# First contraction chunk of the batch-0 query projection: fp32 matmuls read directly from the load ring, with reordered opening passes and a new ring-release semaphore

A Trainium2 kernel in raw Bass, reviewed for correctness before it was run.

## The reference

~~~python
import numpy as np
import jax
import jax.numpy as jnp
def _softmax(x, axis=-1):
    return jax.nn.softmax(x, axis=axis)
def _gelu(x):
    return jax.nn.gelu(x, approximate=True)
def _silu(x):
    return jax.nn.silu(x)
def _sigmoid(x):
    return jax.nn.sigmoid(x)
def _layernorm(x, axis=-1, eps=1e-05):
    m = jnp.mean(x, axis=axis, keepdims=True)
    v = jnp.var(x, axis=axis, keepdims=True)
    return (x - m) / jnp.sqrt(v + eps)
def _scatter_add(tgt, idx, src, axis=0):
    return tgt.at[idx].add(src)
def _segment_sum(src, seg, n):
    return jax.ops.segment_sum(src, seg, n)
kernel_name = 'mk_xattn_seq_d1_seqx_r4_473709'
def setup_inputs(seed: int=0):
    np.random.seed(seed)
    _w = jnp.asarray
    def _rec_inputs():
        import jax
        import jax.numpy as jnp
        _rk = jax.random.key(seed)
        x = -0.000125 + 0.9999 * jax.random.normal(jax.random.fold_in(_rk, 1), (2, 512, 512), jnp.float32)
        _lenS = 512 - jax.random.randint(jax.random.fold_in(_rk, 7), (2,), 0, max(1, 512 // 4) + 1, jnp.int32)
        _lenS2 = 1024 - jax.random.randint(jax.random.fold_in(_rk, 8), (2,), 0, max(1, 1024 // 4) + 1, jnp.int32)
        _ctx_1024P = jax.random.normal(jax.random.fold_in(_rk, 11), (2, 16, 256), jnp.float32)
        _ctx_1024c = jax.random.dirichlet(jax.random.fold_in(_rk, 511), 0.3 * jnp.ones((16,), jnp.float32), (2, 1024))
        _ctx_1024t = jnp.einsum('bsk,bkd->bsd', _ctx_1024c, _ctx_1024P)
        _ctx_1024t = _ctx_1024t * jax.lax.rsqrt(jnp.mean(jnp.square(_ctx_1024t)) + 1e-12) * 0.953939
        ctx_1024 = 4.13588e-05 + 0.999923 * (_ctx_1024t + 0.3 * jax.random.normal(jax.random.fold_in(_rk, 611), (2, 1024, 256), jnp.float32))
        return (x, ctx_1024)
    x, ctx_1024 = _rec_inputs()
    def _L0_xattn_setup():
        import jax, jax.numpy as jnp
        import numpy as np
        EPS = 1e-06
        def _rmsnorm(x, w):
            var = jnp.mean(jnp.square(x), axis=-1, keepdims=True)
            return x * jax.lax.rsqrt(var + EPS) * w
        key = jax.random.key(seed)
        ks = jax.random.split(key, 6)
        B, N, M = (4, 1024, 512)
        d_model, memory_dim = (512, 256)
        hidden_states = jax.random.normal(ks[0], (B, N, d_model), dtype=jnp.float32)
        memory = jax.random.normal(ks[1], (B, M, memory_dim), dtype=jnp.float32)
        W_mem = jax.random.normal(ks[2], (d_model, memory_dim), dtype=jnp.float32) / np.sqrt(memory_dim)
        W_gate = jax.random.normal(ks[3], (d_model, 2 * d_model), dtype=jnp.float32) / np.sqrt(2 * d_model)
        b_gate = jax.random.normal(ks[4], (d_model,), dtype=jnp.float32) * 0.01
        norm_w = jnp.ones((d_model,), dtype=jnp.float32)
        return {'hidden_states': hidden_states, 'memory': memory, 'W_mem': W_mem, 'W_gate': W_gate, 'b_gate': b_gate, 'norm_w': norm_w}
    _L0_xattn_all = _L0_xattn_setup()
    _L0_xattn_in = {k: v for k, v in _L0_xattn_all.items() if k in ('W_mem', 'W_gate', 'b_gate', 'norm_w')}
    del _L0_xattn_all
    return {'x': x, 'ctx_1024': ctx_1024, 'L0_xattn_W_mem': _L0_xattn_in['W_mem'], 'L0_xattn_W_gate': _L0_xattn_in['W_gate'], 'L0_xattn_b_gate': _L0_xattn_in['b_gate'], 'L0_xattn_norm_w': _L0_xattn_in['norm_w']}
def reference(x, ctx_1024, L0_xattn_W_mem, L0_xattn_W_gate, L0_xattn_b_gate, L0_xattn_norm_w):
    import jax
    import jax.numpy as jnp
    def _L0_xattn_ref(hidden_states, memory, W_mem, W_gate, b_gate, norm_w):
        import jax, jax.numpy as jnp
        import numpy as np
        EPS = 1e-06
        def _rmsnorm(x, w):
            var = jnp.mean(jnp.square(x), axis=-1, keepdims=True)
            return x * jax.lax.rsqrt(var + EPS) * w
        D = hidden_states.shape[-1]
        memory_proj = jnp.einsum('bme,de->bmd', memory, W_mem)
        scores = jnp.einsum('bnd,bmd->bnm', hidden_states, memory_proj) / jnp.sqrt(jnp.float32(D))
        attn = jax.nn.softmax(scores, axis=-1)
        memory_context = jnp.einsum('bnm,bmd->bnd', attn, memory_proj)
        gate_input = jnp.concatenate([hidden_states, memory_context], axis=-1)
        gate = jax.nn.sigmoid(jnp.einsum('bnf,df->bnd', gate_input, W_gate) + b_gate)
        fused = hidden_states + gate * memory_context
        return _rmsnorm(fused, norm_w)
    x = _L0_xattn_ref(x, ctx_1024, L0_xattn_W_mem, L0_xattn_W_gate, L0_xattn_b_gate, L0_xattn_norm_w)
    return x
_drawn_inputs = setup_inputs
def setup_inputs(seed=0):
    import zlib
    import numpy as np
    out = dict(_drawn_inputs(seed))
    spreads = {'L0_xattn_norm_w': (1.0, 0.2)}
    factors = {'L0_xattn_b_gate': 53.777}
    for name, (base, spread) in spreads.items():
        noise = np.random.default_rng([zlib.crc32(name.encode()), seed]).standard_normal(out[name].shape)
        drawn = base * np.exp(spread * noise) if base else spread * noise
        out[name] = jnp.asarray(drawn.astype(out[name].dtype))
    for name, factor in factors.items():
        out[name] = (out[name] * factor).astype(out[name].dtype)
    return out
~~~

## The kernel before

This version passed the check below.

~~~python
import concourse.bass as bass
from concourse import mybir
from contextlib import ExitStack
def xattn_kernel(nc, xT, ctxT, ctxN, w_mem, w_memT, w_gateT, x_rows, b_gate, norm_w, out):
    f32 = mybir.dt.float32
    f32r = mybir.dt.float32r
    ALU = mybir.AluOpType
    ACT = mybir.ActivationFunctionType
    AXIS = mybir.AxisListType
    P = 128
    B, _, KD, N = xT.shape
    KE, M = ctxT.shape[2:]
    KM = M // P
    D, E = KD * P, KE * P
    T = N // P
    BANK = 512
    SCALE = float(D) ** -0.5
    EPS = 1e-6
    RING = 10
    WARM = 35
    PAIRS = 3
    PROBS = 3
    assert N == BANK and D == BANK and M == 2 * BANK and KE == 2 and T == 4
    ctx = ExitStack()
    with ctx:
        def sb(name, shape, dt=f32):
            return ctx.enter_context(nc.sbuf_tensor(name, shape, dt))
        def pair(name, shape):
            return sb(name + "_hi", shape, f32r), sb(name + "_lo", shape, f32r)
        def sem(name):
            return ctx.enter_context(nc.semaphore(name))
        xT_s = pair("xT", [P, B, KD, N])
        ctxT_s = pair("ctxT", [P, KE, M])
        ctxN_s = pair("ctxN", [P, KM, E])
        wm_s = pair("wm", [P, KE, KD, P])
        wmT_s = pair("wmT", [P, KE, D])
        wgT_s = pair("wgT", [P, 2 * KD, D])
        qT_s = pair("qT", [P, KE, N])
        pT_s = pair("pT", [P, KM, N])
        aT_s = [w[:, KD:KD + KE] for w in wgT_s]
        wcT_s = [w[:].rearrange("p c k n -> p c (k n)") for w in wm_s]
        ring = sb("ring", [P, RING, BANK])
        QUAD = 32
        NQ = P // QUAD
        squares_of = [ring[:, 2 * n:2 * n + 2].rearrange("p a n -> p (a n)") for n in range(2)]
        placed = [ring[:, 2 * n:2 * n + 2].rearrange("p a n -> p (a n)") for n in range(2, 4)]
        passage = [nc.dram_tensor(f"passage{t}", [P, M], f32).ap() for t in range(T)]
        probs = sb("probs", [P, PROBS, M])
        ident = sb("ident", [P, P])
        warm = sb("warm", [P, P], mybir.dt.bfloat16)
        one = sb("one", [P, 1])
        table = sb("table", [P, 1])
        bias = sb("bias", [P, D])
        gain = sb("gain", [P, D])
        xr = sb("xr", [P, 2, D])
        gate = sb("gate", [P, 2, 1 + D])
        squares = sb("squares", [P, 1 + D])
        res = sb("res", [P, 2, D])
        neg_max = sb("neg_max", [P, B * T])
        row_sum = sb("row_sum", [P, B * T])
        inv_sum = sb("inv_sum", [P, B * T])
        mean_sq = sb("mean_sq", [P, B * T])
        left_sq = sb("left_sq", [P, 1])
        rstd = sb("rstd", [P, B * T])
        neg_half = sb("neg_half", [P, 1])
        wide = ctx.enter_context(nc.psum_tensor("wide", [P, PAIRS, 2, BANK], f32))
        acc = ctx.enter_context(nc.psum_tensor("acc", [P, 2, BANK], f32))
        blocks = []
        index_of = {}
        def block(key, src, operand, *place):
            hi, lo = (o[(slice(None), *place)] for o in operand)
            index_of[key] = len(blocks)
            blocks.append((src, hi, lo, key))
        def wm_block(c, half):
            ks = slice(half * KD // 2, (half + 1) * KD // 2)
            block(("wm", c, half), w_mem[:, c, ks], wm_s, c, ks)
        def xT_block(b, k):
            block(("xT", b, k), xT[b, :, k], xT_s, b, k)
        def ctxT_block(b, c, h):
            cols = slice(h * BANK, (h + 1) * BANK)
            block(("ctxT", b, c, h), ctxT[b, :, c, cols], ctxT_s, c, cols)
        def ctxN_block(b, j):
            rows = slice(2 * j, 2 * j + 2)
            block(("ctxN", b, j), ctxN[b, :, rows], ctxN_s, rows)
        def wgT_block(k):
            block(("wgT", k), w_gateT[:, k], wgT_s, k)
        wm_block(0, 0)
        xT_block(0, 0)
        wm_block(1, 0)
        xT_block(0, 1)
        wm_block(0, 1)
        xT_block(0, 2)
        wm_block(1, 1)
        xT_block(0, 3)
        for c in range(KE):
            for h in range(2):
                ctxT_block(0, c, h)
        for k in range(KD):
            xT_block(1, k)
        for k in range(KD, 2 * KD):
            wgT_block(k)
        for j in range(KM // 2):
            ctxN_block(0, j)
        for h in range(2):
            for c in range(KE):
                ctxT_block(1, c, h)
        for k in range(KD):
            wgT_block(k)
        for c in range(KE):
            block(("wmT", c), w_memT[:, c], wmT_s, c)
        for j in range(KM // 2):
            ctxN_block(1, j)
        NB = len(blocks)
        LAST = B * T - 1
        HALVES = (slice(0, D // 2), slice(D // 2, D))
        def slot(i):
            hi = blocks[i][1]
            if len(hi.shape) == 2:
                return ring[:, i % RING, 0:hi.shape[1]]
            a, c = hi.shape[1:]
            return ring[:, i % RING, 0:a * c].rearrange("p (a c) -> p a c", a=a)
        FIRST_ON_POOL = 28
        BY_ACT = (index_of["xT", 0, 0], index_of["xT", 0, 1])
        dve_lo = list(range(FIRST_ON_POOL))
        pool_lo = list(range(FIRST_ON_POOL, NB))
        loaded = [sem(f"loaded{i}") for i in range(NB)]
        vec_loaded = sem("vec_loaded")
        x_loaded = [sem(f"x_loaded{i}") for i in range(2)]
        stored = [sem(f"stored{i}") for i in range(2)]
        warm_set, one_set, neg_half_set = sem("warm_set"), sem("one_set"), sem("neg_half_set")
        eps_set = sem("eps_set")
        ones_set, ident_set = sem("ones_set"), sem("ident_set")
        act_ready = sem("act_ready")
        hi_act, lo_dve, lo_pool = sem("hi_act"), sem("lo_dve"), sem("lo_pool")
        q_sum, scores_sum, wc_sum, a_sum = sem("q_sum"), sem("scores_sum"), sem("wc_sum"), sem("a_sum")
        ga_sum, mc_sum = sem("ga_sum"), sem("mc_sum")
        ga_half, mc_half = sem("ga_half"), sem("mc_half")
        arg_half, tanh_half = sem("arg_half"), sem("tanh_half")
        turned, squared_up = sem("turned"), sem("squared_up")
        sent = [sem(f"sent{n}") for n in range(2)]
        landed = [sem(f"landed{n}") for n in range(2)]
        q_hi, q_lo = sem("q_hi"), sem("q_lo")
        maxed, exped, summed = sem("maxed"), sem("exped"), sem("summed")
        inv_done, normed = sem("inv_done"), sem("normed")
        pT_hi, pT_lo = sem("pT_hi"), sem("pT_lo")
        wc_hi, wc_lo = sem("wc_hi"), sem("wc_lo")
        a_hi, a_lo = sem("a_hi"), sem("a_lo")
        arg_done, tanh_done = sem("arg_done"), sem("tanh_done")
        gated, fused = sem("gated"), sem("fused")
        gated_half, fused_half = sem("gated_half"), sem("fused_half")
        squared, left_squared = sem("squared"), sem("left_squared")
        rstd_done, res_done = sem("rstd_done"), sem("res_done")
        last_gained, last_left, last_right = sem("last_gained"), sem("last_left"), sem("last_right")
        stored_left, stored_right = sem("stored_left"), sem("stored_right")
        def nth_tile(b, t):
            return T * b + t + 1
        def nth_chunk(b, c):
            return KE * b + c + 1
        uses = [("scores", 0), ("scores", 1), ("scores", 2), ("turn", 0), ("scores", 3), ("turn", 1),
                ("turn", 2), ("wc", 0), ("turn", 3)]
        uses += [("scores", 4), ("scores", 5), ("gate", 0), ("scores", 6), ("gate", 1), ("scores", 7)]
        uses += [("gate", j) for j in range(2, B * T)]
        def banks(kind, j):
            return uses.index((kind, j)) % PAIRS
        def wait_banks(eng, kind, j):
            n = uses.index((kind, j)) - PAIRS
            if n < 0:
                return
            kind, i = uses[n]
            if kind == "scores":
                eng.wait_ge(exped, i + 1)
            elif kind == "turn":
                eng.wait_ge(pT_lo, i + 1)
            elif kind == "wc":
                eng.wait_ge(wc_lo, KE)
            else:
                eng.wait_ge(gated, i + 1)
        def wait_hi(eng, i):
            eng.wait_ge(hi_act, i + 1)
        def wait_lo(eng, i):
            if i < FIRST_ON_POOL:
                eng.wait_ge(lo_dve, dve_lo.index(i) + 1)
            else:
                eng.wait_ge(lo_pool, pool_lo.index(i) + 1)
        def wait_place(eng, key):
            if key[0:2] == ("ctxT", 1):
                eng.wait_ge(scores_sum, T)
            if key[0:2] == ("ctxN", 1):
                eng.wait_ge(a_sum, nth_chunk(0, KE - 1))
        def by_quarter(operand, t):
            rows = operand[:, :, t * P:(t + 1) * P]
            return rows.rearrange("p k (q n) -> p q k n", q=NQ)
        def from_quarters(t):
            return placed[t % 2].rearrange("p (q k n) -> p q k n", q=NQ, k=KM)
        block_ctx = ctx.enter_context(nc.Block())
        @block_ctx.sync
        def _(sp):
            def load_x(j):
                sp.dma_start(xr[:, j % 2], x_rows[j]).then_inc(x_loaded[j % 2], 16)
            for i, (src, _, _, key) in enumerate(blocks):
                if i in BY_ACT:
                    continue
                if i >= RING:
                    wait_hi(sp, i - RING)
                    wait_lo(sp, i - RING)
                sp.dma_start(slot(i), src).then_inc(loaded[i], 16)
                if key == ("ctxT", 1, KE - 1, 1):
                    sp.dma_start(bias[:], b_gate.partition_broadcast(P)).then_inc(vec_loaded, 16)
                    sp.dma_start(gain[:], norm_w.partition_broadcast(P)).then_inc(vec_loaded, 16)
                    load_x(0)
                    load_x(1)
            def next_x(j):
                sp.wait_ge(fused, j - 1)
                load_x(j)
            def store(j):
                sp.wait_ge(res_done, j + 1)
                sp.dma_start(out[j], res[:, j % 2]).then_inc(stored[j % 2], 16)
            def send(t):
                sp.wait_ge(squared_up, t + 1)
                sp.dma_start(passage[t], squares_of[t % 2]).then_inc(sent[t % 2], 16)
            def fetch(t):
                if t < 2:
                    wait_lo(sp, NB - 1)
                else:
                    sp.wait_ge(pT_lo, T + t - 1)
                sp.wait_ge(sent[t % 2], 16 * (t // 2 + 1))
                quarters = passage[t].rearrange("(q j) (r f) -> r j q f", q=NQ, r=NQ)
                for r in range(NQ):
                    sp.dma_start(placed[t % 2][r * QUAD:(r + 1) * QUAD].rearrange("j (q f) -> j q f", q=NQ),
                                 quarters[r]).then_inc(landed[t % 2], 16)
            send(0)
            fetch(0)
            send(1)
            fetch(1)
            next_x(2)
            store(0)
            send(2)
            fetch(2)
            next_x(3)
            store(1)
            send(3)
            fetch(3)
            next_x(4)
            store(2)
            for j in range(3, LAST):
                if j + 2 < B * T:
                    next_x(j + 2)
                store(j)
            sp.wait_ge(last_left, 1)
            sp.dma_start(out[LAST, :, HALVES[0]], res[:, LAST % 2, HALVES[0]]).then_inc(stored_left, 16)
            for j, done in enumerate(stored):
                sp.wait_ge(done, 16 * (B * T // 2 - j))
            sp.wait_ge(stored_left, 16)
            sp.wait_ge(stored_right, 16)
        @block_ctx.gpsimd
        def _(pool):
            nc.gpsimd.memset(neg_half[:], -0.5).then_inc(neg_half_set, 1)
            nc.gpsimd.memset(ident[:], 1.0).then_inc(ones_set, 1)
            pool.wait_ge(ones_set, 1)
            nc.gpsimd.affine_select(ident[:], ident[:], [[-1, P]], ALU.is_equal, 0.0, base=0,
                                    channel_multiplier=1).then_inc(ident_set, 1)
            def split_lo(i):
                _, hi, lo, key = blocks[i]
                wait_hi(pool, i)
                wait_place(pool, key)
                nc.gpsimd.tensor_tensor(lo, slot(i), hi.bitcast(f32), ALU.subtract).then_inc(lo_pool, 1)
            def norm_factor(j):
                pool.wait_ge(squared, j + 1)
                col = slice(j, j + 1)
                nc.gpsimd.tensor_tensor(rstd[:, col], mean_sq[:, col], neg_half[:], ALU.pow)\
                    .then_inc(rstd_done, 1)
            for i in pool_lo:
                split_lo(i)
            pool.wait_ge(neg_half_set, 1)
            for j in range(B * T):
                norm_factor(j)
        @block_ctx.scalar
        def _(act):
            for i in BY_ACT:
                nc.scalar.dma_start(slot(i), blocks[i][0]).then_inc(loaded[i], 16)
            act.wait_ge(one_set, 1)
            nc.scalar.activation(table[:], one[:], ACT.Exp).then_inc(act_ready, 1)
            def split_hi(*ids):
                for i in ids:
                    _, hi, _, key = blocks[i]
                    act.wait_ge(loaded[i], 16)
                    wait_place(act, key)
                    nc.scalar.activation(hi, slot(i), ACT.Copy).then_inc(hi_act, 1)
            def query_hi(b, c):
                act.wait_ge(q_sum, nth_chunk(b, c))
                if b:
                    act.wait_ge(scores_sum, T)
                nc.scalar.activation(qT_s[0][:, c], acc[:, c], ACT.Copy, scale=SCALE).then_inc(q_hi, 1)
            def exponentials(j):
                act.wait_ge(maxed, j + 1)
                if j - PROBS >= T:
                    act.wait_ge(squared_up, j - PROBS - T + 1)
                elif j >= PROBS:
                    act.wait_ge(turned, j - PROBS + 1)
                nc.scalar.activation(probs[:, j % PROBS].rearrange("p (h m) -> p h m", h=2),
                                     wide[:, banks("scores", j)], ACT.Exp, bias=neg_max[:, j:j + 1],
                                     accum_out=row_sum[:, j:j + 1]).then_inc(exped, 1)
            def placed_hi(t):
                act.wait_ge(landed[t % 2], 16 * NQ * (t // 2 + 1))
                if t == 0:
                    act.wait_ge(a_sum, nth_chunk(0, KE - 1))
                nc.scalar.activation(by_quarter(pT_s[0], t), from_quarters(t), ACT.Copy).then_inc(pT_hi, 1)
            def turned_hi(j):
                act.wait_ge(turned, j + 1)
                rows = slice(j % T * P, (j % T + 1) * P)
                nc.scalar.activation(pT_s[0][:, :, rows],
                                     wide[:, banks("turn", j)].rearrange("p h (k n) -> p (h k) n", n=P),
                                     ACT.Copy).then_inc(pT_hi, 1)
            def weight_hi(c):
                act.wait_ge(wc_sum, c + 1)
                nc.scalar.activation(wcT_s[0][:, c], wide[:, banks("wc", 0), c], ACT.Copy).then_inc(wc_hi, 1)
            def attended_hi(b, c):
                act.wait_ge(a_sum, nth_chunk(b, c))
                if b:
                    act.wait_ge(mc_sum, nth_tile(b - 1, T - 1))
                nc.scalar.activation(aT_s[0][:, c], acc[:, c], ACT.Copy).then_inc(a_hi, 1)
            def gate_tanh(j):
                act.wait_ge(arg_done, j + 1)
                nc.scalar.activation(gate[:, j % 2, 1:], gate[:, j % 2, 1:], ACT.Tanh, scale=0.5)\
                    .then_inc(tanh_done, 1)
            def mean_square(j):
                act.wait_ge(fused, j + 1)
                if j == 0:
                    act.wait_ge(eps_set, 1)
                nc.scalar.activation(squares[:], gate[:, j % 2], ACT.Square, scale=SCALE,
                                     accum_out=mean_sq[:, j:j + 1]).then_inc(squared, 1)
            split_hi(0, 1, 2, 3, 4, 5, 6, 7, 8, 9)
            query_hi(0, 0)
            split_hi(10)
            query_hi(0, 1)
            split_hi(11, 12, 13)
            exponentials(0)
            split_hi(14, 15)
            exponentials(1)
            split_hi(16)
            exponentials(2)
            turned_hi(0)
            split_hi(17, 18)
            turned_hi(1)
            exponentials(3)
            query_hi(1, 0)
            split_hi(19)
            query_hi(1, 1)
            turned_hi(2)
            split_hi(20, 21)
            weight_hi(0)
            turned_hi(3)
            split_hi(22, 23)
            weight_hi(1)
            split_hi(*range(24, 34))
            attended_hi(0, 0)
            attended_hi(0, 1)
            split_hi(*range(34, NB))
            exponentials(4)
            exponentials(5)
            gate_tanh(0)
            placed_hi(0)
            mean_square(0)
            exponentials(6)
            gate_tanh(1)
            placed_hi(1)
            mean_square(1)
            exponentials(7)
            gate_tanh(2)
            mean_square(2)
            placed_hi(2)
            gate_tanh(3)
            placed_hi(3)
            mean_square(3)
            for c in range(KE):
                attended_hi(1, c)
            for j in range(T, LAST):
                gate_tanh(j)
                mean_square(j)
            for h, cols in enumerate(HALVES):
                half = gate[:, LAST % 2, 1:][:, cols]
                act.wait_ge(arg_half, h + 1)
                nc.scalar.activation(half, half, ACT.Tanh, scale=0.5).then_inc(tanh_half, 1)
            act.wait_ge(squared, LAST)
            act.wait_ge(fused_half, 1)
            left = slice(0, 1 + HALVES[0].stop)
            nc.scalar.activation(squares[:, left], gate[:, LAST % 2, left], ACT.Square,
                                 scale=SCALE, accum_out=left_sq[:]).then_inc(left_squared, 1)
            right = res[:, LAST % 2, HALVES[1]]
            act.wait_ge(last_gained, 2)
            act.wait_ge(rstd_done, LAST + 1)
            nc.scalar.activation(right, right, ACT.Copy, scale=rstd[:, LAST:]).then_inc(last_right, 1)
            act.wait_ge(last_right, 1)
            nc.scalar.dma_start(out[LAST, :, HALVES[1]], right).then_inc(stored_right, 16)
        @block_ctx.vector
        def _(dve):
            nc.vector.memset(warm[:].bitcast(mybir.dt.uint32), 0).then_inc(warm_set, 1)
            nc.vector.memset(one[:], 1.0).then_inc(one_set, 1)
            nc.vector.memset(gate[:, :, 0:1], (EPS * D) ** 0.5).then_inc(eps_set, 1)
            def split_lo(*ids):
                for i in ids:
                    _, hi, lo, key = blocks[i]
                    wait_hi(dve, i)
                    wait_place(dve, key)
                    nc.vector.tensor_tensor(lo, slot(i), hi.bitcast(f32), ALU.subtract).then_inc(lo_dve, 1)
            def query_lo(b, c):
                dve.wait_ge(q_hi, nth_chunk(b, c))
                nc.vector.scalar_tensor_tensor(out=qT_s[1][:, c], in0=acc[:, c], scalar=SCALE,
                                               in1=qT_s[0][:, c].bitcast(f32), op0=ALU.mult,
                                               op1=ALU.subtract).then_inc(q_lo, 1)
            def row_max(j):
                dve.wait_ge(scores_sum, j + 1)
                nc.vector.reduce_max(neg_max[:, j:j + 1], wide[:, banks("scores", j)], AXIS.XY,
                                     negate=True).then_inc(maxed, 1)
            def normalize(j):
                dve.wait_ge(exped, j + 1)
                nc.vector.reciprocal(inv_sum[:, j:j + 1], row_sum[:, j:j + 1]).then_inc(inv_done, 1)
                dve.wait_ge(inv_done, j + 1)
                nc.vector.tensor_scalar(probs[:, j % PROBS], probs[:, j % PROBS], inv_sum[:, j:j + 1], None,
                                        ALU.mult).then_inc(normed, 1)
            def square_up(t):
                dve.wait_ge(normed, T + t + 1)
                if t < 2:
                    wait_lo(dve, NB - 7 + 2 * t)
                    wait_hi(dve, NB - 7 + 2 * t)
                else:
                    dve.wait_ge(sent[t % 2], 16 * (t // 2))
                nc.vector.transpose(squares_of[t % 2].rearrange("p (r k n) -> p k r n", r=NQ, k=KM),
                                    probs[:, (T + t) % PROBS].rearrange("p (k r n) -> p k r n", r=NQ, k=KM))\
                    .then_inc(squared_up, 1)
            def placed_lo(t):
                dve.wait_ge(pT_hi, T + t + 1)
                nc.vector.tensor_tensor(by_quarter(pT_s[1], t), from_quarters(t),
                                        by_quarter(pT_s[0], t).bitcast(f32), ALU.subtract).then_inc(pT_lo, 1)
            def turned_lo(j):
                dve.wait_ge(pT_hi, j + 1)
                rows = slice(j % T * P, (j % T + 1) * P)
                nc.vector.tensor_tensor(pT_s[1][:, :, rows],
                                        wide[:, banks("turn", j)].rearrange("p h (k n) -> p (h k) n", n=P),
                                        pT_s[0][:, :, rows].bitcast(f32), ALU.subtract).then_inc(pT_lo, 1)
            def weight_lo(c):
                dve.wait_ge(wc_hi, c + 1)
                nc.vector.tensor_tensor(wcT_s[1][:, c], wide[:, banks("wc", 0), c],
                                        wcT_s[0][:, c].bitcast(f32), ALU.subtract).then_inc(wc_lo, 1)
            def attended_lo(b, c):
                dve.wait_ge(a_hi, nth_chunk(b, c))
                nc.vector.tensor_tensor(aT_s[1][:, c], acc[:, c], aT_s[0][:, c].bitcast(f32),
                                        ALU.subtract).then_inc(a_lo, 1)
            def gate_arg(j):
                if j == 0:
                    dve.wait_ge(vec_loaded, 32)
                dve.wait_ge(ga_sum, j + 1)
                if j >= 2:
                    dve.wait_ge(squared, j - 1)
                    dve.wait_ge(res_done, j - 1)
                nc.vector.tensor_tensor(gate[:, j % 2, 1:], wide[:, banks("gate", j), 0], bias[:], ALU.add)\
                    .then_inc(arg_done, 1)
            def gated_context(j):
                dve.wait_ge(tanh_done, j + 1)
                dve.wait_ge(mc_sum, j + 1)
                nc.vector.scalar_tensor_tensor(out=gate[:, j % 2, 1:], in0=gate[:, j % 2, 1:], scalar=1.0,
                                               in1=wide[:, banks("gate", j), 1], op0=ALU.add,
                                               op1=ALU.mult).then_inc(gated, 1)
            def fuse(j):
                dve.wait_ge(gated, j + 1)
                dve.wait_ge(x_loaded[j % 2], 16 * (j // 2 + 1))
                nc.vector.scalar_tensor_tensor(out=gate[:, j % 2, 1:], in0=gate[:, j % 2, 1:],
                                               scalar=0.5, in1=xr[:, j % 2],
                                               op0=ALU.mult, op1=ALU.add).then_inc(fused, 1)
            def finish(j):
                dve.wait_ge(rstd_done, j + 1)
                if j >= 2:
                    dve.wait_ge(stored[j % 2], 16 * (j // 2))
                nc.vector.scalar_tensor_tensor(out=res[:, j % 2], in0=gate[:, j % 2, 1:],
                                               scalar=rstd[:, j:j + 1], in1=gain[:],
                                               op0=ALU.mult, op1=ALU.mult).then_inc(res_done, 1)
            def finish_last():
                n = LAST % 2
                row = gate[:, n, 1:]
                for i, cols in enumerate(HALVES):
                    dve.wait_ge(ga_half, i + 1)
                    if i == 0:
                        dve.wait_ge(squared, LAST - 1)
                        dve.wait_ge(res_done, LAST - 1)
                    nc.vector.tensor_tensor(row[:, cols], wide[:, banks("gate", LAST), i, cols],
                                            bias[:, cols], ALU.add).then_inc(arg_half, 1)
                finish(LAST - 1)
                dve.wait_ge(x_loaded[n], 16 * (LAST // 2 + 1))
                for i, cols in enumerate(HALVES):
                    dve.wait_ge(tanh_half, i + 1)
                    dve.wait_ge(mc_half, i + 1)
                    nc.vector.scalar_tensor_tensor(out=row[:, cols], in0=row[:, cols], scalar=1.0,
                                                   in1=acc[:, i, cols], op0=ALU.add,
                                                   op1=ALU.mult).then_inc(gated_half, 1)
                    dve.wait_ge(gated_half, i + 1)
                    nc.vector.scalar_tensor_tensor(out=row[:, cols], in0=row[:, cols], scalar=0.5,
                                                   in1=xr[:, n, cols], op0=ALU.mult,
                                                   op1=ALU.add).then_inc(fused_half, 1)
                dve.wait_ge(fused_half, 2)
                dve.wait_ge(left_squared, 1)
                nc.vector.tensor_tensor_reduce(squares[:, 1 + HALVES[1].start:], row[:, HALVES[1]],
                                               row[:, HALVES[1]], 1.0 / D, left_sq[:], ALU.mult, ALU.add,
                                               mean_sq[:, LAST:]).then_inc(squared, 1)
                dve.wait_ge(stored[n], 16 * (LAST // 2))
                for cols in HALVES:
                    nc.vector.tensor_tensor(res[:, n, cols], row[:, cols], gain[:, cols], ALU.mult)\
                        .then_inc(last_gained, 1)
                dve.wait_ge(last_gained, 1)
                dve.wait_ge(rstd_done, LAST + 1)
                nc.vector.tensor_scalar(res[:, n, HALVES[0]], res[:, n, HALVES[0]], rstd[:, LAST:], None,
                                        ALU.mult).then_inc(last_left, 1)
            split_lo(0, 1, 2, 3, 4, 5, 6, 7, 8, 9)
            query_lo(0, 0)
            split_lo(10)
            query_lo(0, 1)
            split_lo(11, 12)
            row_max(0)
            split_lo(13)
            row_max(1)
            normalize(0)
            split_lo(14)
            row_max(2)
            split_lo(15)
            normalize(1)
            normalize(2)
            split_lo(16)
            turned_lo(0)
            split_lo(17)
            row_max(3)
            turned_lo(1)
            split_lo(18)
            normalize(3)
            query_lo(1, 0)
            split_lo(19)
            query_lo(1, 1)
            turned_lo(2)
            split_lo(20)
            weight_lo(0)
            split_lo(21)
            turned_lo(3)
            split_lo(22, 23)
            weight_lo(1)
            split_lo(24, 25, 26, 27)
            attended_lo(0, 0)
            attended_lo(0, 1)
            row_max(4)
            normalize(4)
            row_max(5)
            square_up(0)
            normalize(5)
            gate_arg(0)
            square_up(1)
            gated_context(0)
            fuse(0)
            row_max(6)
            placed_lo(0)
            finish(0)
            normalize(6)
            gate_arg(1)
            square_up(2)
            gated_context(1)
            fuse(1)
            row_max(7)
            placed_lo(1)
            finish(1)
            normalize(7)
            gate_arg(2)
            square_up(3)
            gated_context(2)
            fuse(2)
            placed_lo(2)
            finish(2)
            gate_arg(3)
            gated_context(3)
            fuse(3)
            placed_lo(3)
            finish(3)
            for c in range(KE):
                attended_lo(1, c)
            for j in range(T, LAST):
                gate_arg(j)
                if j > T:
                    finish(j - 1)
                gated_context(j)
                fuse(j)
            finish_last()
        @block_ctx.tensor
        def _(pe):
            HI, LO = 0, 1
            def keep_warm(n):
                for _ in range(n):
                    nc.tensor.matmul(wide[:, PAIRS - 1, 1, 0:P], warm[:], warm[:], start=True, stop=True)
            def queries(b, c, ks):
                if b and ks[0] == 0:
                    pe.wait_ge(q_lo, nth_chunk(b - 1, c))
                for k in ks:
                    wm_i, xT_i = index_of["wm", c, 2 * k // KD], index_of["xT", b, k]
                    for left, right in ((HI, HI), (LO, HI), (HI, LO)):
                        if (left, right) == (HI, HI):
                            wait_hi(pe, wm_i)
                            wait_hi(pe, xT_i)
                        elif left == LO:
                            wait_lo(pe, wm_i)
                        else:
                            wait_lo(pe, xT_i)
                        last = nc.tensor.matmul(acc[:, c], wm_s[left][:, c, k], xT_s[right][:, b, k],
                                                start=(k == 0 and (left, right) == (HI, HI)),
                                                stop=(k == KD - 1 and (left, right) == (HI, LO)))
                if ks[-1] == KD - 1:
                    last.then_inc(q_sum, 1)
            def scores(j):
                b, t = j // T, j % T
                rows = slice(t * P, (t + 1) * P)
                wait_banks(pe, "scores", j)
                for c in range(KE):
                    for h in range(2):
                        cols = slice(h * BANK, (h + 1) * BANK)
                        i = index_of["ctxT", b, c, h]
                        order = ((HI, HI), (HI, LO), (LO, HI)) if h == 0 else ((HI, HI), (LO, HI), (HI, LO))
                        for left, right in order:
                            if t == 0:
                                if (left, right) == (HI, HI):
                                    wait_hi(pe, i)
                                    pe.wait_ge(q_hi, nth_chunk(b, c))
                                elif right == LO:
                                    wait_lo(pe, i)
                                else:
                                    pe.wait_ge(q_lo, nth_chunk(b, c))
                            last = nc.tensor.matmul(wide[:, banks("scores", j), h], qT_s[left][:, c, rows],
                                                    ctxT_s[right][:, c, cols],
                                                    start=(c == 0 and (left, right) == (HI, HI)),
                                                    stop=(c == KE - 1 and (left, right) == order[-1]))
                last.then_inc(scores_sum, 1)
            def turn(j):
                if j == 0:
                    pe.wait_ge(ident_set, 1)
                wait_banks(pe, "turn", j)
                pe.wait_ge(normed, j + 1)
                by_position = wide[:, banks("turn", j)].rearrange("p h (k n) -> p (h k) n", n=P)
                for k in range(KM):
                    last = nc.tensor.transpose(by_position[:, k], probs[:, j % PROBS, k * P:(k + 1) * P],
                                               ident[:])
                last.then_inc(turned, 1)
            def gate_weights(c):
                if c == 0:
                    wait_banks(pe, "wc", 0)
                for left, right in ((HI, HI), (HI, LO), (LO, HI)):
                    for k in range(KD):
                        i = index_of["wgT", KD + k]
                        if c == 0 and (left, right) == (HI, HI):
                            wait_hi(pe, i)
                        if c == 0 and right == LO:
                            wait_lo(pe, i)
                        last = nc.tensor.matmul(wide[:, banks("wc", 0), c], wm_s[left][:, c, k],
                                                wgT_s[right][:, KD + k],
                                                start=(k == 0 and (left, right) == (HI, HI)),
                                                stop=(k == KD - 1 and left == LO))
                last.then_inc(wc_sum, 1)
            def attended(b):
                if b == 0:
                    pe.wait_ge(q_lo, nth_chunk(1, KE - 1))
                else:
                    pe.wait_ge(a_lo, nth_chunk(b - 1, KE - 1))
                pe.wait_ge(pT_hi, nth_tile(b, T - 1))
                for left, right in ((HI, HI), (LO, HI), (HI, LO)):
                    if right == LO:
                        pe.wait_ge(pT_lo, nth_tile(b, T - 1))
                    for k in range(KM):
                        i = index_of["ctxN", b, k // 2]
                        if (left, right) == (HI, HI):
                            wait_hi(pe, i)
                        elif left == LO:
                            wait_lo(pe, i)
                        for c in range(KE):
                            last = nc.tensor.matmul(acc[:, c], ctxN_s[left][:, k, c * P:(c + 1) * P],
                                                    pT_s[right][:, k],
                                                    start=(k == 0 and (left, right) == (HI, HI)),
                                                    stop=(k == KM - 1 and right == LO))
                            if k == KM - 1 and right == LO:
                                last.then_inc(a_sum, 1)
            def gate_from_x(j):
                b, rows = j // T, slice(j % T * P, (j % T + 1) * P)
                wait_banks(pe, "gate", j)
                for h, cols in enumerate(HALVES if j == LAST else (slice(0, D),)):
                    for left, right in ((HI, HI), (HI, LO), (LO, HI)):
                        for k in range(KD):
                            if j == 0 and (left, right) == (HI, HI):
                                wait_hi(pe, index_of["wgT", k])
                            if j == 0 and right == LO:
                                wait_lo(pe, index_of["wgT", k])
                            nc.tensor.matmul(wide[:, banks("gate", j), h, cols], xT_s[left][:, b, k, rows],
                                             wgT_s[right][:, k, cols],
                                             start=(k == 0 and (left, right) == (HI, HI)), stop=False)
            def gate_from_attended(j):
                b, rows = j // T, slice(j % T * P, (j % T + 1) * P)
                if j % T == 0:
                    pe.wait_ge(a_lo, nth_chunk(b, KE - 1))
                if j == 0:
                    pe.wait_ge(wc_lo, KE)
                for h, cols in enumerate(HALVES if j == LAST else (slice(0, D),)):
                    for left, right in ((HI, HI), (HI, LO), (LO, HI)):
                        for c in range(KE):
                            last = nc.tensor.matmul(wide[:, banks("gate", j), h, cols], aT_s[left][:, c, rows],
                                                    wcT_s[right][:, c, cols], start=False,
                                                    stop=(left == LO and c == KE - 1))
                    last.then_inc(ga_half if j == LAST else ga_sum, 1)
            def context(j):
                b, rows = j // T, slice(j % T * P, (j % T + 1) * P)
                for i, cols in enumerate(HALVES if j == LAST else (slice(0, D),)):
                    sums = acc[:, i, cols] if j == LAST else wide[:, banks("gate", j), 1]
                    for left, right in ((HI, HI), (HI, LO), (LO, HI)):
                        for c in range(KE):
                            if j == 0 and (left, right) == (HI, HI):
                                wait_hi(pe, index_of["wmT", c])
                            if j == 0 and right == LO:
                                wait_lo(pe, index_of["wmT", c])
                            last = nc.tensor.matmul(sums, aT_s[left][:, c, rows],
                                                    wmT_s[right][:, c, cols],
                                                    start=(c == 0 and (left, right) == (HI, HI)),
                                                    stop=(left == LO and c == KE - 1))
                    last.then_inc(mc_half if j == LAST else mc_sum, 1)
            pe.wait_ge(warm_set, 1)
            keep_warm(WARM)
            for k in range(KD // 2):
                for c in range(KE):
                    queries(0, c, (k,))
            for c in range(KE):
                queries(0, c, range(KD // 2, KD))
            scores(0)
            scores(1)
            scores(2)
            queries(1, 0, range(KD))
            turn(0)
            scores(3)
            turn(1)
            queries(1, 1, range(KD))
            turn(2)
            gate_weights(0)
            turn(3)
            gate_weights(1)
            attended(0)
            for t in range(T):
                if t == 0:
                    scores(4)
                if t < T - 1:
                    scores(5 + t)
                gate_from_x(t)
                gate_from_attended(t)
                context(t)
            gate_from_x(T)
            gate_from_x(T + 1)
            attended(1)
            gate_from_x(T + 2)
            for j in range(T, LAST):
                gate_from_attended(j)
                context(j)
            gate_from_x(LAST)
            gate_from_attended(LAST)
            context(LAST)
def kernel(x, ctx_1024, L0_xattn_W_mem, L0_xattn_W_gate, L0_xattn_b_gate, L0_xattn_norm_w):
    import numpy as np
    import concourse.bacc as bacc
    from concourse.bass_utils import run_bass_kernel_spmd
    P = 128
    x, mem, wm, wg = (np.asarray(a) for a in (x, ctx_1024, L0_xattn_W_mem, L0_xattn_W_gate))
    B, N, D = x.shape
    M, E = mem.shape[1:]
    KD, KE, KM = D // P, E // P, M // P
    arrays = {
        "xT": x.reshape(B, N, KD, P).transpose(0, 3, 2, 1),
        "ctxT": mem.reshape(B, M, KE, P).transpose(0, 3, 2, 1),
        "ctxN": mem.reshape(B, KM, P, E).transpose(0, 2, 1, 3),
        "w_mem": wm.reshape(KD, P, KE, P).transpose(1, 2, 0, 3),
        "w_memT": wm.reshape(D, KE, P).transpose(2, 1, 0),
        "w_gateT": wg.reshape(D, 2 * KD, P).transpose(2, 1, 0),
        "x_rows": x.reshape(B * N // P, P, D),
        "b_gate": np.asarray(L0_xattn_b_gate),
        "norm_w": np.asarray(L0_xattn_norm_w),
    }
    arrays = {name: np.ascontiguousarray(a) for name, a in arrays.items()}
    nc = bacc.Bacc("TRN2", target_bir_lowering=False, num_devices=1)
    args = [nc.dram_tensor(name, a.shape, mybir.dt.from_np(a.dtype), kind="ExternalInput").ap()
            for name, a in arrays.items()]
    out = nc.dram_tensor("out", (B * N // P, P, D), mybir.dt.float32, kind="ExternalOutput").ap()
    xattn_kernel(nc, *args, out)
    r = run_bass_kernel_spmd(nc, [arrays], core_ids=[0])
    return r.results[0]["out"].reshape(B, N, D)
~~~

## The change

The change starts the query projection earlier by not waiting for the hi/lo split of the first operands. For batch 0 and k = 0, one fp32 matmul per output chunk reads `w_mem` and `xT` straight from their ring slots once the DMAs land, replacing three float32r passes. The k = 1 passes are regrouped so that those needing the low part of `xT` come last. A semaphore `plain_read` keeps the ring from reloading those slots until the PE has read them.

~~~diff
--- before.py
+++ after.py
@@ -120,8 +120,9 @@
             a, c = hi.shape[1:]
             return ring[:, i % RING, 0:a * c].rearrange("p (a c) -> p a c", a=a)
         FIRST_ON_POOL = 28
         BY_ACT = (index_of["xT", 0, 0], index_of["xT", 0, 1])
+        PLAIN = (index_of["wm", 0, 0], index_of["xT", 0, 0], index_of["wm", 1, 0])
         dve_lo = list(range(FIRST_ON_POOL))
         pool_lo = list(range(FIRST_ON_POOL, NB))
         loaded = [sem(f"loaded{i}") for i in range(NB)]
         vec_loaded = sem("vec_loaded")
@@ -138,8 +139,9 @@
         arg_half, tanh_half = sem("arg_half"), sem("tanh_half")
         turned, squared_up = sem("turned"), sem("squared_up")
         sent = [sem(f"sent{n}") for n in range(2)]
         landed = [sem(f"landed{n}") for n in range(2)]
+        plain_read = sem("plain_read")
         q_hi, q_lo = sem("q_hi"), sem("q_lo")
         maxed, exped, summed = sem("maxed"), sem("exped"), sem("summed")
         inv_done, normed = sem("inv_done"), sem("normed")
         pT_hi, pT_lo = sem("pT_hi"), sem("pT_lo")
@@ -202,8 +204,10 @@
                     continue
                 if i >= RING:
                     wait_hi(sp, i - RING)
                     wait_lo(sp, i - RING)
+                    if i - RING in PLAIN:
+                        sp.wait_ge(plain_read, 1 if i - RING == PLAIN[0] else KE)
                 sp.dma_start(slot(i), src).then_inc(loaded[i], 16)
                 if key == ("ctxT", 1, KE - 1, 1):
                     sp.dma_start(bias[:], b_gate.partition_broadcast(P)).then_inc(vec_loaded, 16)
                     sp.dma_start(gain[:], norm_w.partition_broadcast(P)).then_inc(vec_loaded, 16)
@@ -589,23 +593,30 @@
             HI, LO = 0, 1
             def keep_warm(n):
                 for _ in range(n):
                     nc.tensor.matmul(wide[:, PAIRS - 1, 1, 0:P], warm[:], warm[:], start=True, stop=True)
-            def queries(b, c, ks):
+            def plain_queries(c):
+                wm_i, xT_i = index_of["wm", c, 0], index_of["xT", 0, 0]
+                pe.wait_ge(loaded[wm_i], 16)
+                pe.wait_ge(loaded[xT_i], 16)
+                nc.tensor.matmul(acc[:, c], slot(wm_i)[:, 0], slot(xT_i), start=True,
+                                 stop=False).then_inc(plain_read, 1)
+            PASSES = ((HI, HI), (LO, HI), (HI, LO))
+            def queries(b, c, ks, passes=PASSES):
                 if b and ks[0] == 0:
                     pe.wait_ge(q_lo, nth_chunk(b - 1, c))
                 for k in ks:
                     wm_i, xT_i = index_of["wm", c, 2 * k // KD], index_of["xT", b, k]
-                    for left, right in ((HI, HI), (LO, HI), (HI, LO)):
+                    for left, right in passes:
                         if (left, right) == (HI, HI):
                             wait_hi(pe, wm_i)
                             wait_hi(pe, xT_i)
                         elif left == LO:
                             wait_lo(pe, wm_i)
                         else:
                             wait_lo(pe, xT_i)
                         last = nc.tensor.matmul(acc[:, c], wm_s[left][:, c, k], xT_s[right][:, b, k],
-                                                start=(k == 0 and (left, right) == (HI, HI)),
+                                                start=(b == 1 and k == 0 and (left, right) == (HI, HI)),
                                                 stop=(k == KD - 1 and (left, right) == (HI, LO)))
                 if ks[-1] == KD - 1:
                     last.then_inc(q_sum, 1)
             def scores(j):
@@ -720,11 +731,15 @@
                                                     stop=(left == LO and c == KE - 1))
                     last.then_inc(mc_half if j == LAST else mc_sum, 1)
             pe.wait_ge(warm_set, 1)
             keep_warm(WARM)
-            for k in range(KD // 2):
+            for c in range(KE):
+                plain_queries(c)
+            for k in range(1, KD // 2):
                 for c in range(KE):
-                    queries(0, c, (k,))
+                    queries(0, c, (k,), PASSES[:2])
+                for c in range(KE):
+                    queries(0, c, (k,), PASSES[2:])
             for c in range(KE):
                 queries(0, c, range(KD // 2, KD))
             scores(0)
             scores(1)
~~~

## The check

The check is the build for the chip, then a run in the instruction-level simulator with its race detector on. The run must end, and the outputs must be finite and agree with the reference within bounds. The ways it can end:

A. it passes
B. a data race: two accesses to the same memory (SBUF, PSUM or DRAM) that nothing orders, a PSUM bank conflict among them
C. a semaphore race: a wait that different increments can meet, or an increment or clear that is not ordered with a wait and can change what the wait sees
D. deadlock or hang: instructions wait on each other for ever, whether the build finds the cycle, the simulator stops, or the run times out
E. NaN or inf turns up in an output or on the way
F. wrong values: finite, but they differ from the reference by more than the check allows
G. a read of memory that was never written or still holds another tile's data, or an access out of bounds
H. the build refuses the kernel: no space, an operand or instruction that the hardware rules do not allow, or a check of the builder such as low-precision accumulation
I. the chip stops the program with an error

## The review, before the run

**Ring slots, the new reader.** Block order gives `wm(0,0)`=0, `xT(0,0)`=1, `wm(1,0)`=2, `xT(0,1)`=3, so `PLAIN` = (0, 1, 2). The PE now reads slots 0 to 2.
- Write before read: `pe.wait_ge(loaded[wm_i], 16)` and the same for `xT_i`. Each block has its own semaphore and one DMA, so 16 means all of it has landed. Block 1 is loaded from the ACT queue onto the same `loaded[1]`.
- Read before overwrite: blocks 10, 11 and 12 reuse slots 0, 1 and 2. Slot 0 is read only by the c = 0 matmul, and SP waits for `plain_read` ≥ 1. Slot 1 is read by both matmuls and slot 2 by the second, so SP waits for KE = 2. Only the PE increments this semaphore, in order, to a total of 2.
- The existing `wait_hi` and `wait_lo` still cover the ACT and DVE readers. ACT and PE reading one slot together is harmless.
- The later `squares_of` overlay on slots 0 to 3 is ordered behind the reloads, and so behind the PE reads.

**Operand shapes.** The `wm` hi view is [P, 2, 128], so `slot(wm_i)` is [P, 2, 128] and `[:, 0]` is the k = 0 chunk [128, 128]. The `xT` slot is [P, 512]. The output `acc[:, c]` is one 512-column fp32 bank. Both operands are fp32, so dtypes do not mix within an instruction.

**PSUM accumulation.** This place deserves the least trust, because an fp32 matmul opens a group that float32r matmuls continue.
- The plain matmul has `start=True, stop=False`. Later batch-0 passes have `start=False`, because the flag is now `b == 1 and k == 0 and ...`. Batch 1 still opens its own group.
- The Trainium skill's "PSUM — Partial Sum Buffer" page ties accumulation to the written bits of a bank and quadrant. The output is fp32 in PSUM for either input type.
- `acc[:, 0]` and `acc[:, 1]` are different banks, so interleaving c does not let one start clear the other's bits.
- The k = 0 product is counted once: the batch-0 loop now begins at `range(1, KD // 2)`, then covers k = 2 and 3. For k = 1, `PASSES[:2]` and `PASSES[2:]` give three passes for each c.
- The stop flag and the `q_sum` increment remain on k = 3, giving 1 and then 2.

**Waits removed from the PE.** `queries(0, c, (0,))` waited for the hi and lo parts of blocks 0 to 2.
- Blocks 0 and 2 are still waited for through `("wm", c, 0)` at k = 1.
- Block 1 is not named again, but `hi_act` and `lo_dve` count in block order. Waiting for block 3 means ≥ 4, which covers block 1 before `gate_from_x` reads `xT_s[:, 0, 0]`.
- Batch 1 reads `wm_s` k = 0 after those waits.

**Deadlock.** The plain matmuls need only `warm_set` and `loaded[0..2]`, all initial loads with no ring wait. SP's new waits begin at block 10. The PE needs nothing from block 10 onward before it increments `plain_read`, so there is no cycle.

**Bank conflicts.** ACT reads `acc[:, 0]` after `q_sum` ≥ 1, while the PE may still write `acc[:, 1]`, a different bank. Batch 1 still waits for `q_lo` before its start. `keep_warm` writes only `wide`.

**Build.** `PASSES` is defined before it is used as a default. About 98 semaphores are declared, below the 256 on the core, of which some are reserved. An fp32 matmul loads its own weights, and N = 512 fits one bank.

**Numerics.** One fp32 product replaces hi·hi + lo·hi + hi·lo, which dropped lo·lo. Precision is not reduced. Every slot byte read was written by its DMA.

Each suspicion closes on a line of code. What remains is a possible builder or simulator objection to mixing fp32 and float32r matmuls in one group.

A 91%, B 2%, C 1%, D 1%, E 0.5%, F 2%, G 0.5%, H 2%, I 0%.

Forecast: A

## The result

The version passed the check. It also gave the right result on a Trainium2 chip.

## An earlier try

An earlier version of this change failed with a data race:

~~~text
RaceCondition: Single-core race (core 0)
WRITE(ring) without proper synchronization with prior op READ(ring) which is PE instruction #37, but this WRITE is only synchronized with PE instructions through #36. The current op is SDMA packets on HWDGE queue of SP (qSPDynamicHW) engines 0,1,2,3,4,5,6,7,8,9,10,11,12,13,14,15 (#9 on engine 0).
Prior Instruction I-773 :  PE Matmult wait:S[loaded1]>=16 out=[dt.float32@acc_set+512:[[1024, 128], [1, 512]]] in=[dt.float32@ring_set+512:[[5120, 128], [1, 512]], dt.float32@ring_set+1024:[[5120, 128], [1, 128]]] start_tensor_calc=True stop_tensor_calc=False tile_size=(128, 128) tile_position=(0, 0)  update:S[plain_read]++1
Current Instruction I-67 :  SP DMACopy wait:S[plain_read]>=1 out=[dt.float32@ring_set+512:[[5120, 128], [1, 512]]] in=[dt.float32@ctxT_set+1536:[[2048, 128], [1, 512]]] queue=qSPDynamicHW mode=Copy oob_is_err=True cce_op=AluOpType.bypass single_packet=False ant_dge_precooked=True  update:S[loaded11]+=16
~~~

From that version to this one:

~~~diff
--- before.py
+++ after.py
@@ -206,7 +206,7 @@
                     wait_hi(sp, i - RING)
                     wait_lo(sp, i - RING)
                     if i - RING in PLAIN:
-                        sp.wait_ge(plain_read, 1 + (i - RING) // 2)
+                        sp.wait_ge(plain_read, 1 if i - RING == PLAIN[0] else KE)
                 sp.dma_start(slot(i), src).then_inc(loaded[i], 16)
                 if key == ("ctxT", 1, KE - 1, 1):
                     sp.dma_start(bias[:], b_gate.partition_broadcast(P)).then_inc(vec_loaded, 16)
@@ -600,12 +600,13 @@
                 pe.wait_ge(loaded[xT_i], 16)
                 nc.tensor.matmul(acc[:, c], slot(wm_i)[:, 0], slot(xT_i), start=True,
                                  stop=False).then_inc(plain_read, 1)
-            def queries(b, c, ks):
+            PASSES = ((HI, HI), (LO, HI), (HI, LO))
+            def queries(b, c, ks, passes=PASSES):
                 if b and ks[0] == 0:
                     pe.wait_ge(q_lo, nth_chunk(b - 1, c))
                 for k in ks:
                     wm_i, xT_i = index_of["wm", c, 2 * k // KD], index_of["xT", b, k]
-                    for left, right in ((HI, HI), (LO, HI), (HI, LO)):
+                    for left, right in passes:
                         if (left, right) == (HI, HI):
                             wait_hi(pe, wm_i)
                             wait_hi(pe, xT_i)
@@ -735,7 +736,9 @@
                 plain_queries(c)
             for k in range(1, KD // 2):
                 for c in range(KE):
-                    queries(0, c, (k,))
+                    queries(0, c, (k,), PASSES[:2])
+                for c in range(KE):
+                    queries(0, c, (k,), PASSES[2:])
             for c in range(KE):
                 queries(0, c, range(KD // 2, KD))
             scores(0)
~~~

## Which parts matter

Each of these was run through the same check:

- the change without its part at lines 607 to 726 (from `start=(k == 0 and (left, right) == (HI, HI)),`) of the kernel before: deadlocked ("DeadlockException: Deadlock detected! / simulate(): machine quiescent with 36 timeline(s) still parked — deadlock: /   core 0 I-222: parked on SemWait { wait: SyncWait { sync_type: semaphore, id: 150, ant_name: Some("hi_act"), wait_mode: sem_ge_imm, wait_value: Some(29), wait_reg: None }, receive_overhead_ns: 35 }")

## Why

The riskiest place is the reuse of ring slots 0 to 2, which now have a third reader. Blocks 0, 1 and 2 are `wm(0,0)`, `xT(0,0)` and `wm(1,0)`. With `RING = 10`, blocks 10, 11 and 12 overwrite them. The old `wait_hi` and `wait_lo` order only the ACT and DVE readers. The PE's direct reads are ordered by `sp.wait_ge(plain_read, 1 if i - RING == PLAIN[0] else KE)`.

The count must follow the readers of each slot. `plain_queries(0)` reads slots 0 and 1, and `plain_queries(1)` reads slots 2 and 1. Slot 0 is therefore free at 1, while slots 1 and 2 are free only at 2, which is `KE`.

The earlier try used `1 + (i - RING) // 2`. That gives 1, 1 and 2, so slot 1 was released one matmul too soon. The race report shows exactly this.
- The writer is the DMA into `ring_set+512` (slot 1), which waits `S[plain_read]>=1` and updates `S[loaded11]`.
- The reader writes `acc_set+512`, the second bank of `acc`, so it is the c = 1 matmul. It reads `ring_set+512` and `ring_set+1024`, which are slots 1 and 2.

The try also had ungrouped k = 1 passes. The reported pair does not involve them, and the new wait value closes that pair.

The second place is liveness. The run without lines 607 to 726 keeps SP's new wait but loses the calls to `plain_queries`, the only code that increments `plain_read`. In code order, SP stops before reloading block 10. The increment it needs would have come from the PE right after `keep_warm(WARM)`, and no instruction supplies it.

Block 10 never arrives, so ACT stops in `split_hi(10)` with `hi_act` at 10. The printed wait for 29 is `wait_hi` on block 28, the first block in `pool_lo`. The PE needs block 10 in `scores(0)`, DVE never splits block 28, and SP is still at block 10. By elimination the waiter is Pool, which is a victim and not the cause. In the full version both plain matmuls need only `warm_set` and initial loads, so no cycle forms.

The third place is accumulation. The plain matmul opens each `acc[:, c]` with `start=True`. The Trainium skill's "PSUM — Partial Sum Buffer" page says such a start clears the written bits of the whole bank on the quadrants it writes. The two chunks sit in different banks, so neither start disturbs the other.

No batch-0 pass restarts the bank, because the calls begin at `range(1, KD // 2)` and `k == 0` never occurs for b = 0. The added `b == 1 and` therefore changes no emitted flag in this call sequence. Keeping the old loop from k = 0 beside the plain matmuls would add that product twice, or restart the bank under the old flag (not run).

The k = 1 passes still name blocks 0 and 2 through `("wm", c, 0)`; the PE no longer waits by name for the split of block 1. `hi_act` and `lo_dve` count in block order, so the k = 1 waits on block 3 (≥ 4) cover block 1 before `gate_from_x` reads `xT_s[:, 0, 0]`.

The evidence does not isolate the flag edit or the k = 1 regrouping, neither of which was run alone, and no timing is shown. That an fp32 matmul can open a group continued by float32r matmuls is shown only by the passing simulator run and the right result on the chip.

## On a chip

A simulator pass alone leaves open how the real PSUM treats one accumulation group that mixes an fp32 opener with float32r passes; the Trainium skill's "PSUM — Partial Sum Buffer" page says a mistake in the written bits gives wrong numbers without an error. Here the result states that the chip run was right, which answers it for this kernel and these inputs. Nothing shown says how often the chip ran or with what timing.

## The review in hindsight

The forecast was right, and the deciding step was counting the readers of each slot: "Slot 0 is read only by the c = 0 matmul, and SP waits for `plain_read` ≥ 1" and "Slot 1 is read by both matmuls and slot 2 by the second, so SP waits for KE = 2". The earlier try failed on exactly that count, for slot 1. The deadlock paragraph also held: it named `plain_read` as the new dependency and found its increments ahead of any need for block 10, and the run with the calls left out shows that those increments are necessary.

One stated reason was true but not needed. The review wrote "Later batch-0 passes have `start=False`, because the flag is now `b == 1 and k == 0 and ...`". The call sites already ensure this: batch 0 starts at `range(1, KD // 2)`, so the old expression would also be false there. The conclusion stands.

Least trust went to the mixed fp32 and float32r group. The shown failures lay instead in the ring release and its increments, which the review had checked and worked out correctly.

## What to carry to other kernels

When a buffer in a ring gains a new reader, count for each slot which instruction of that reader is the last to touch it, and make the release wait for that count. An operand shared by several matmuls is free only after the last of them; a formula over the slot index can fit its neighbours and miss it, as the earlier try did at slot 1. Check also that every new wait has its increments emitted on a path that does not depend on the wait, since a missing producer can be reported as a different semaphore on a different engine.
